# Reworked hand-over from the attention layers to the FFN: batched mean-row broadcast, earlier first chunk, new PSUM bank plan

A Trainium2 kernel in raw Bass, reviewed for correctness before it was run.

## The reference

~~~python
import numpy as np
import jax
import jax.numpy as jnp
def _softmax(x, axis=-1):
    return jax.nn.softmax(x, axis=axis)
def _gelu(x):
    return jax.nn.gelu(x, approximate=True)
def _silu(x):
    return jax.nn.silu(x)
def _sigmoid(x):
    return jax.nn.sigmoid(x)
def _layernorm(x, axis=-1, eps=1e-05):
    m = jnp.mean(x, axis=axis, keepdims=True)
    v = jnp.var(x, axis=axis, keepdims=True)
    return (x - m) / jnp.sqrt(v + eps)
def _scatter_add(tgt, idx, src, axis=0):
    return tgt.at[idx].add(src)
def _segment_sum(src, seg, n):
    return jax.ops.segment_sum(src, seg, n)
kernel_name = 'mk_seq_postln_d1_jaxref_r8_9871b7'
def setup_inputs(seed: int=0):
    np.random.seed(seed)
    _w = jnp.asarray
    def _L0_attn_setup():
        import jax, jax.numpy as jnp
        import numpy as np
        N_LAYER = 12
        N_HEAD = 16
        N_EMBD = 128
        key = jax.random.key(seed)
        k0, k1, k2 = jax.random.split(key, 3)
        B, T, C = (4, 256, N_EMBD)
        inputs_embeds = jax.random.normal(k0, (B, T, C), dtype=jnp.float32)
        Wqkv = jax.random.normal(k1, (N_LAYER, 3 * C, C), dtype=jnp.float32) * 0.0002
        bqkv = jnp.zeros((N_LAYER, 3 * C), dtype=jnp.float32)
        Wproj = jax.random.normal(k2, (N_LAYER, C, C), dtype=jnp.float32) * 0.0002
        bproj = jnp.zeros((N_LAYER, C), dtype=jnp.float32)
        return {'inputs_embeds': inputs_embeds, 'Wqkv': Wqkv, 'bqkv': bqkv, 'Wproj': Wproj, 'bproj': bproj}
    _L0_attn_in = _L0_attn_setup()
    def _L0_ffn_setup():
        import jax, jax.numpy as jnp
        import numpy as np
        DIM = 128
        HIDDEN = 384
        SCALE = 1.0 / 127.0
        def _dequant(w_int, dtype):
            return w_int.astype(dtype) * jnp.asarray(SCALE, dtype)
        key = jax.random.key(seed)
        k_x, k_g, k_u, k_d = jax.random.split(key, 4)
        x = jax.random.normal(k_x, (4, 256, DIM), dtype=jnp.float32)
        w_gate = jax.random.randint(k_g, (HIDDEN, DIM), -127, 128, dtype=jnp.int32)
        w_up = jax.random.randint(k_u, (HIDDEN, DIM), -127, 128, dtype=jnp.int32)
        w_down = jax.random.randint(k_d, (DIM, HIDDEN), -127, 128, dtype=jnp.int32)
        return {'x': x, 'w_gate': w_gate, 'w_up': w_up, 'w_down': w_down}
    _L0_ffn_in = _L0_ffn_setup()
    _d = {'L0_attn_inputs_embeds': _L0_attn_in['inputs_embeds'], 'L0_attn_Wqkv': _L0_attn_in['Wqkv'], 'L0_attn_bqkv': _L0_attn_in['bqkv'], 'L0_attn_Wproj': _L0_attn_in['Wproj'], 'L0_attn_bproj': _L0_attn_in['bproj'], 'L0_ffn_w_gate': _L0_ffn_in['w_gate'], 'L0_ffn_w_up': _L0_ffn_in['w_up'], 'L0_ffn_w_down': _L0_ffn_in['w_down']}
    _x0 = _d['L0_attn_inputs_embeds']
    _d['L0_attn_inputs_embeds'] = jax.random.normal(jax.random.fold_in(jax.random.key(seed), 1), (16, 256, 128), dtype=_x0.dtype)
    del _x0
    return _d
def reference(L0_attn_inputs_embeds, L0_attn_Wqkv, L0_attn_bqkv, L0_attn_Wproj, L0_attn_bproj, L0_ffn_w_gate, L0_ffn_w_up, L0_ffn_w_down):
    def _L0_attn_ref(inputs_embeds, Wqkv, bqkv, Wproj, bproj):
        import jax, jax.numpy as jnp
        import numpy as np
        N_LAYER = 12
        N_HEAD = 16
        N_EMBD = 128
        B, T, C = inputs_embeds.shape
        H = N_HEAD
        D = C // H
        scale = 1.0 / np.sqrt(D).astype(np.float32)
        x = inputs_embeds
        for i in range(N_LAYER):
            qkv = x @ Wqkv[i].T + bqkv[i]
            q, k, v = jnp.split(qkv, 3, axis=-1)
            q = q.reshape(B, T, H, D).transpose(0, 2, 1, 3)
            k = k.reshape(B, T, H, D).transpose(0, 2, 1, 3)
            v = v.reshape(B, T, H, D).transpose(0, 2, 1, 3)
            att = jnp.einsum('bhqd,bhkd->bhqk', q, k) * scale
            y = jnp.einsum('bhqk,bhkd->bhqd', att, v)
            y = y.transpose(0, 2, 1, 3).reshape(B, T, C)
            x = y @ Wproj[i].T + bproj[i] + x
        return x
    def _L0_ffn_ref(x, w_gate, w_up, w_down):
        import jax, jax.numpy as jnp
        import numpy as np
        DIM = 128
        HIDDEN = 384
        SCALE = 1.0 / 127.0
        def _dequant(w_int, dtype):
            return w_int.astype(dtype) * jnp.asarray(SCALE, dtype)
        wg = _dequant(w_gate, x.dtype)
        wu = _dequant(w_up, x.dtype)
        wd = _dequant(w_down, x.dtype)
        gate = jnp.einsum('bsd,hd->bsh', x, wg)
        up = jnp.einsum('bsd,hd->bsh', x, wu)
        h = jax.nn.silu(gate) * up
        return jnp.einsum('bsh,dh->bsd', h, wd)
    x = L0_attn_inputs_embeds
    x = _layernorm(x + _L0_attn_ref(x, L0_attn_Wqkv, L0_attn_bqkv, L0_attn_Wproj, L0_attn_bproj), axis=-1)
    x = _layernorm(x + _L0_ffn_ref(x, L0_ffn_w_gate, L0_ffn_w_up, L0_ffn_w_down), axis=-1)
    return x
_drawn_inputs = setup_inputs
def setup_inputs(seed=0):
    import zlib
    import numpy as np
    out = dict(_drawn_inputs(seed))
    spreads = {'L0_attn_bqkv': (0.0, 0.8), 'L0_attn_bproj': (0.0, 0.1)}
    factors = {'L0_attn_Wqkv': 8.0, 'L0_attn_Wproj': 8.0}
    for name, (base, spread) in spreads.items():
        noise = np.random.default_rng([zlib.crc32(name.encode()), seed]).standard_normal(out[name].shape)
        drawn = base * np.exp(spread * noise) if base else spread * noise
        out[name] = jnp.asarray(drawn.astype(out[name].dtype))
    for name, factor in factors.items():
        out[name] = (out[name] * factor).astype(out[name].dtype)
    return out
~~~

## The kernel before

This version passed the check below.

Parts that the change does not touch are left out, as marked.

~~~python
from contextlib import ExitStack
import numpy as np
import concourse.bass as bass
from concourse import mybir
F32 = mybir.dt.float32
F32R = mybir.dt.float32r
I32 = mybir.dt.int32
ALU = mybir.AluOpType
ACT = mybir.ActivationFunctionType
AX_X = mybir.AxisListType.X
P = 128
LAYERS = 12
BATCHES = 16
T = 256
HEADS = 16
HEAD = P // HEADS
QUAD = 32
QUADS = P // QUAD
GROUPS = 4
GB = BATCHES // GROUPS
PAIRS = BATCHES // 2
HIDDEN = 384
HC = HIDDEN // P
TILES = BATCHES * T // P
CT = 4
CHUNKS = TILES // CT
EPS = 1e-5
WARM_START = 7
LOW_LAYER = 2
SCALE_ATT = float(np.float32(1.0) / np.sqrt(np.float32(HEAD)))
SCALE_W = float(np.float32(1.0 / 127.0))
WQ, WK, WV, WP = 0, QUADS * P, (QUADS + 1) * P, (QUADS + 2) * P
BQ = (QUADS + 3) * P
BK, BV, BP = BQ + QUAD, BQ + QUAD + P, BQ + QUAD + 2 * P
WCOLS = BP + 1
C_ID, C_PROJ, C_BLK, C_HOT = 0, P, 2 * P, 2 * P + QUAD
C_ONE = C_HOT + GB
CCOLS = C_ONE + 1
S_H, S_B, S_MU, SCOLS = 0, P, 2 * P, 2 * P + 2
def build(nc, x_tok, x_chan, weights, ffn_weights, consts, out):
    x_v = x_tok.rearrange("p (t c) -> p t c", t=TILES)
    out_v = out.rearrange("(n t p) c -> n p t c", p=P, t=CT)
    with ExitStack() as ctx:
        def sb(name, shape, dt=F32):
            return ctx.enter_context(nc.sbuf_tensor(name, shape, dt))
        def sem(name):
            return ctx.enter_context(nc.semaphore(name))
        ps = ctx.enter_context(nc.psum_tensor("ps", [P, 8, 512], F32))
        WARM_BANK = 7
        HALF_BANKS = (slice(0, 4), slice(4, 8))
        GK_BANKS = (2, 3, 0, 1)
        ROWS_BANK = 6
        M_BANKS = (6, 7, 4, 5)
        H_BANKS = (0, 1, 4, 5)
        SHIFT_BANK = 3
        PAIR_BANKS = (slice(2, 4), slice(6, 8), slice(0, 2), slice(4, 6))
        A_BANKS = (0, 1, 2, 3)
        NUB_BANKS = (5, 6, 7, 6)
        Z_BANK, HT_BANK, DOWN_BANK = 4, 5, 6
        GATE_BANKS, UP_BANKS = (0, 2, 7), (1, 3, 0)
        cst = sb("cst", [P, CCOLS])
        ident = cst[:, C_ID:C_ID + P]
        project = cst[:, C_PROJ:C_PROJ + P]
        blk = cst[:, C_BLK:C_BLK + QUAD]
        one_hot = cst[:, C_HOT:C_HOT + GB]
        xt = sb("xt", [P, TILES, P + 1])
        xchan = sb("xchan", [P, BATCHES * T])
        gram_raw = sb("gram_raw", [P, BATCHES, P + 1])
        gram = sb("gram", [P, BATCHES, P])
        state_hi = sb("state_hi", [P, BATCHES, SCOLS], F32R)
        state_lo = sb("state_lo", [P, BATCHES, SCOLS], F32R)
        state_hi_f = state_hi[:].bitcast(F32)
# ... lines 73 to 96 left out
        fw_int = sb("fw_int", [P, 3 * HIDDEN], I32)
        wd_mean = sb("wd_mean", [P, HC])
        low_most = sb("low_most", [P, 1])
        low_flag = sb("low_flag", [1, 1], I32)
        wp_mean = sb("wp_mean", [P, 1])
        wp_cent = sb("wp_cent", [P, P])
        nu_part = sb("nu_part", [P, BATCHES])
        silu_first = sb("silu_first", [P, 1])
        xc = sb("xc", [P, 2, CT * P])
        z = sb("z", [P, 2, CT, P])
        sq = sb("sq", [P, CT, P])
        var1 = sb("var1", [P, CT])
        ve1 = sb("ve1", [P, CT])
# ... lines 110 to 170 left out
        u_done = sem("u_done")
        b_hi_ready = sem("b_hi_ready")
        b_lo_ready = sem("b_lo_ready")
        bsum_ready = sem("bsum_ready")
        wp_chain = sem("wp_chain")
        nu_part_ready = sem("nu_part_ready")
        nub_done = sem("nub_done")
        nub_ready = sem("nub_ready")
        a_done = sem("a_done")
        a_ready = sem("a_ready")
        xc_ready = sem("xc_ready")
        z_done = sem("z_done")
        z_ready = sem("z_ready")
# ... lines 184 to 200 left out
        block = ctx.enter_context(nc.Block())
        def group(tile, g):
            return tile[:, GB * g:GB * (g + 1), :]
        def loop(eng, count):
            return nc.Fori(0, count, engines=(eng.engine,), hint_back_edge=True)
        def every_layer(layer):
            for k in range(LAYERS):
                layer(k % 2, lambda per, count, k=k: per * k + count, k == LAYERS - 1, k == 0)
        def products(k):
            return ps[:, k, :].rearrange("p (b c) -> p b c", b=GB)
        def one_product(k, b):
            return ps[:, k, P * (b % GB):P * (b % GB + 1)]
        def mu_column(b):
            return means[:, QUAD * (b // GB) + b % GB:QUAD * (b // GB) + b % GB + 1]
        def by_group(part):
            return part.rearrange("p (g b) k -> p g k b", b=GB)
        def s_banks(h):
            return ps[:, HALF_BANKS[h], 0:2 * P]
        def n_banks(h):
            return ps[:, HALF_BANKS[h], 2 * P:4 * P]
        def pair_banks(e):
# ... lines 222 to 226 left out
        def _(sp):
# ... lines 228 to 230 left out
            sp.dma_start(w[:, 0, :], weights[0]).then_inc(w_in[0], 16)
            sp.dma_start(cst[:, :], consts).then_inc(cst_in, 16)
            for i in range(1, PAIRS, 2):
                sp.wait_ge(x_in[i], 16)
# ... lines 235 to 237 left out
            for k in range(LAYERS - 2):
                sp.wait_ge(n_done, 2 * k + 2)
                sp.wait_ge(shift_ready, k + 1)
                sp.dma_start(w[:, k % 2, :], weights[k + 2]).then_inc(w_in[k % 2], 16)
            for c in range(CHUNKS - 1):
# ... lines 243 to 248 left out
                             o[:, (CHUNKS - 1) * CT * P:].rearrange("p (t c) -> p t c", t=CT)[:, halves[h], :]).then_inc(out_done, 16)
            sp.wait_ge(out_done, 16 * (CHUNKS + 1))
        @block.gpsimd
        def _(pool):
            nc.gpsimd.memset(shift[:, :, :], 0.0).then_inc(zeros_set, 1)
            nc.gpsimd.memset(means[:, :], 0.0).then_inc(zeros_set, 1)
            nc.gpsimd.memset(state_lo_f[:, :, S_B:SCOLS], 0.0).then_inc(b_lo_ready, PAIRS)
            nc.gpsimd.memset(minus_half[:, :], -0.5).then_inc(o_ready, 1)
            def centre(c, slot):
                nc.gpsimd.tensor_tensor(
                    xc[:, slot, :].rearrange("p (b t) -> p b t", b=2),
                    xchan[:, bass.ds(c * (CT * P), CT * P)].rearrange("p (b t) -> p b t", b=2),
                    neg_mu0[:, bass.ds(c * 2, 2)].unsqueeze(2).to_broadcast([P, 2, T]), ALU.add).then_inc(xc_ready, 1)
            def layer(s, at, last, first):
                if last:
                    pool.wait_ge(b_lo_ready, at(PAIRS, PAIRS))
                    pool.wait_ge(kdiag_ready, at(1, 1))
                    for g in range(GROUPS):
                        nc.gpsimd.tensor_tensor(group(bsum, g), state_hi_f[:, GB * g:GB * (g + 1), S_B:S_B + P],
                                                state_lo_f[:, GB * g:GB * (g + 1), S_B:S_B + P],
                                                ALU.add).then_inc(bsum_ready, 1)
                    return
                for g in range(GROUPS):
                    pool.wait_ge(step_hi_ready, at(GROUPS, g + 1))
                    nc.gpsimd.tensor_tensor(group(step_lo, g), group(step, g), group(step_hi_f, g),
                                            ALU.subtract).then_inc(step_lo_ready, 1)
                if at(1, 0) == 1:
                    pool.wait_ge(ffn_chain, 2)
                    nc.gpsimd.tensor_tensor(wgu_lo[:, :], fw[:, 0:2 * HIDDEN], wgu_hi[:, :].bitcast(F32),
                                            ALU.subtract).then_inc(ffn_w_ready, 1)
                    pool.wait_ge(xchan_in, 16)
                    pool.wait_ge(means_ready, 2)
                    centre(0, 0)
                    centre(1, 1)
            every_layer(layer)
            def rstd(n, ve, ve_ready, r, r_ready):
                pool.wait_ge(ve_ready, n + 1)
                nc.gpsimd.tensor_tensor(r[:, :], ve[:, :], minus_half[:, :], ALU.pow).then_inc(r_ready, 1)
            def rstd1_part(n):
                rstd(n, ve1, ve1_ready, rstd1, rstd1_ready)
            def norm2(n):
                rstd(n, ve2, ve2_ready, rstd2, rstd2_ready)
                pool.wait_ge(rstd2_ready, n + 1)
                nc.gpsimd.tensor_tensor(
                    o[:, bass.ds(n * (CT * P), CT * P)].rearrange("p (t c) -> p t c", t=CT), y[:, :, :],
                    rstd2[:, :].unsqueeze(2).to_broadcast([P, CT, P]), ALU.mult).then_inc(o_ready, 1)
            def chunk(c, slot, ahead=4):
                if ahead >= 2:
                    pool.wait_ge(h1_ready, (c + 1) * CT + CT)
                    rstd1_part(c + 2)
                if ahead > 0:
                    norm2(c)
                if ahead >= 4:
                    pool.wait_ge(z_done, c + 3)
                    centre(c + 4, slot)
            pool.wait_ge(o_ready, 1)
            rstd1_part(0)
            pool.wait_ge(z_done, 1)
            centre(2, 0)
            pool.wait_ge(h1_ready, CT)
            rstd1_part(1)
            pool.wait_ge(z_done, 2)
            centre(3, 1)
            for c in range(CHUNKS):
                chunk(c, c % 2, CHUNKS - 1 - c)
            for h in range(2):
                pool.wait_ge(ve2_ready, CHUNKS + h)
                nc.gpsimd.tensor_tensor(rstd2[:, halves[h]], ve2[:, halves[h]], minus_half[:, halves[h]], ALU.pow).then_inc(rstd2_ready, 1)
        @block.scalar
        def _(act):
            per = TILES // PAIRS
            for i in range(1, PAIRS, 2):
                act.dma_start(xt[:, per * i:per * (i + 1), :], x_v[:, per * i:per * (i + 1), :]).then_inc(x_in[i], 16)
            act.wait_ge(warm_set, 1)
            nc.scalar.activation(silu_first[:, :], warm[:, 0:1], ACT.Silu)
            for pair in range(PAIRS):
                act.wait_ge(gram_done, pair + 1)
                nc.scalar.mul(gram_raw[:, 2 * pair:2 * pair + 2, :],
                              ps[:, pair, 0:2 * (P + 1)].rearrange("p (b c) -> p b c", b=2), 1.0 / T).then_inc(gram_copied, 1)
            def layer(s, at, last, first):
                for g in range(GROUPS):
                    act.wait_ge(gk_done, at(GROUPS, g + 1))
                    nc.scalar.copy(group(gk, g), products(GK_BANKS[g])).then_inc(gk_ready, 1)
                for h in range(2):
                    act.wait_ge(s_done, at(2, h + 1))
                    nc.scalar.copy(s_rows[:, h, 0:2, :], s_banks(h)[:, 0:2, :]).then_inc(s_low_half_ready, 1)
                if last:
                    return
                def step_high(g):
                    act.wait_ge(step_ready, at(GROUPS, g + 1))
                    nc.scalar.copy(group(step_hi, g), group(step, g)).then_inc(step_hi_ready, 1)
                def h_high(g):
                    act.wait_ge(h_done, at(GROUPS, g + 1))
                    nc.scalar.copy(state_hi[:, GB * g:GB * (g + 1), S_H:S_H + P],
                                   products(H_BANKS[g])).then_inc(h_hi_ready, 1)
                step_high(0)
                step_high(1)
# ... lines 346 to 351 left out
                for e in range(PAIRS):
                    two = pair_banks(e)
                    act.wait_ge(u_done, at(PAIRS, e + 1))
                    nc.scalar.copy(gram[:, 2 * e:2 * e + 2, :], ps[:, two, 0:P]).then_inc(gram_ready, 1)
                    nc.scalar.copy(state_hi[:, 2 * e:2 * e + 2, S_B:S_B + P], ps[:, two, P:2 * P]).then_inc(b_hi_ready, 1)
                    if first and e == 4:
                        act.wait_ge(fw_in, 16)
                        nc.scalar.copy(fw[:, 0:2 * HIDDEN], fw_int[:, 0:2 * HIDDEN]).then_inc(ffn_chain, 1)
                if first:
                    nc.scalar.mul(fw[:, 2 * HIDDEN:], fw_int[:, 2 * HIDDEN:], SCALE_W).then_inc(wd_scaled, 1)
                    act.wait_ge(ffn_chain, 1)
                    nc.scalar.copy(wgu_hi[:, :], fw[:, 0:2 * HIDDEN]).then_inc(ffn_chain, 1)
            every_layer(layer)
            def nub_copy(g):
                act.wait_ge(nub_done, g + 1)
                nc.scalar.copy(group(nu_b, g), products(NUB_BANKS[g])).then_inc(nub_ready, 1)
            def norm1(n, slot):
                act.wait_ge(rstd1_ready, n + 1)
                if not isinstance(n, int) or n:
                    act.wait_ge(y_ready, n)
                for t in range(CT):
                    nc.scalar.activation(h1[:, slot, t, :], z[:, slot, t, :], ACT.Copy, scale=rstd1[:, t:t + 1])\
                        .then_inc(h1_ready, 1)
            def ht_copy(n):
                act.wait_ge(ht_done, n + 1)
                nc.scalar.copy(ht_hi[:, :], ps[:, HT_BANK, :]).then_inc(ht_hi_ready, 1)
            def gate(n, j):
                act.wait_ge(gate_done, n * HC + (j + 1))
                nc.scalar.activation(sg[:, j, :], ps[:, GATE_BANKS[j], :], ACT.Silu, scale=SCALE_W).then_inc(silu_ready, 1)
            def chunk(c, slot, last=False):
                gate(c, 0)
                if not last:
                    norm1(c + 1, 1 - slot)
                gate(c, 1)
                gate(c, 2)
                if not last:
                    ht_copy(c + 1)
            nub_copy(0)
            nub_copy(1)
            norm1(0, 0)
            nub_copy(2)
            ht_copy(0)
            nub_copy(3)
            for c in range(CHUNKS):
                chunk(c, c % 2, last=c == CHUNKS - 1)
        @block.vector
        def _(dve):
            nc.vector.memset(warm[:, :], 0.0).then_inc(warm_set, 1)
            dve.wait_ge(cst_in, 16)
            nc.vector.tensor_copy(state_hi[:, :, S_B:S_B + P], ident.unsqueeze(1).to_broadcast([P, BATCHES, P])).then_inc(b_set, 1)
            nc.vector.memset(var1[:, :], 0.0).then_inc(hid_ready, HC)
            dve.wait_ge(gram_copied, PAIRS)
            dve.wait_ge(zeros_set, 2)
            nc.vector.tensor_copy(means_by_group, gram_raw[:, :, P].rearrange("p (g b) -> p g b", b=GB).unsqueeze(2)
                                  .to_broadcast([P, GROUPS, 2, GB])).then_inc(mu_ready, PAIRS)
            nc.vector.tensor_copy(mu0[:, :], gram_raw[:, :, P]).then_inc(means_ready, 1)
            nc.vector.tensor_scalar(neg_mu0[:, :], gram_raw[:, :, P], -1.0, None, ALU.mult).then_inc(means_ready, 1)
            dve.wait_ge(mu_ready, PAIRS)
            dve.wait_ge(b_set, 1)
            dve.wait_ge(b_lo_ready, PAIRS)
            def layer(s, at, last, first):
                dve.wait_ge(w_in[s], at(8, 16 - 8 * s))
                dve.wait_ge(mean_done, at(1, 1))
                nc.vector.tensor_tensor(rows[:, :], ps[:, ROWS_BANK, 0:2 * P], w[:, s, BK:BK + 2 * P],
                                        ALU.add).then_inc(rows_ready, 1)
                dve.wait_ge(rows_ready, at(1, 1))
                nc.vector.tensor_tensor(kdiag[:, :, :], rows[:, 0:P].unsqueeze(1).to_broadcast([P, GB, P]),
                                        one_hot.unsqueeze(2).to_broadcast([P, GB, P]), ALU.mult).then_inc(kdiag_ready, 1)
                if s == 1 and at(1, 0) == 1:
                    dve.wait_ge(wd_scaled, 1)
                    nc.vector.tensor_reduce(wd_mean[:, :], wd, AX_X, ALU.add).then_inc(wd_summed, 1)
                    dve.wait_ge(wd_summed, 1)
                    nc.vector.tensor_scalar(wd_mean[:, :], wd_mean[:, :], 1.0 / P, None, ALU.mult).then_inc(wd_meaned, 1)
                    dve.wait_ge(wd_meaned, 1)
                    nc.vector.tensor_tensor(wd, wd, wd_mean[:, :].unsqueeze(2).to_broadcast([P, HC, P]),
                                            ALU.subtract).then_inc(ffn_w_ready, 1)
                if at(1, 0) == LOW_LAYER:
                    dve.wait_ge(ffn_w_ready, 2)
                    nc.vector.tensor_reduce(low_most[:, :], wgu_lo[:].bitcast(F32), AX_X, ALU.max,
                                            apply_absolute_value=True).then_inc(low_most_ready, 1)
                if at(1, 0) == LAYERS - 2:
                    dve.wait_ge(w_in[1 - s], 16 * LAYERS // 2)
                    nc.vector.tensor_reduce(wp_mean[:, :], w[:, 1 - s, WP:WP + P], AX_X, ALU.add).then_inc(wp_chain, 1)
                    dve.wait_ge(wp_chain, 1)
                    nc.vector.tensor_scalar(wp_mean[:, :], wp_mean[:, :], 1.0 / P, None, ALU.mult).then_inc(wp_chain, 1)
                    dve.wait_ge(wp_chain, 2)
                    nc.vector.tensor_scalar(wp_cent[:, :], w[:, 1 - s, WP:WP + P], wp_mean[:, :], None,
# ... lines 439 to 444 left out
                def take_blocks(g):
                    dve.wait_ge(m_done, at(GROUPS, g + 1))
                    nc.vector.tensor_tensor(group(mt, g), ps[:, M_BANKS[g], 0:P].rearrange("p (b i) -> p b i", b=GB),
                                            blk.unsqueeze(1).to_broadcast([P, GB, QUAD]), ALU.mult).then_inc(m_ready, 1)
                def take_s(h):
                    dve.wait_ge(s_done, at(2, h + 1))
                    nc.vector.tensor_copy(s_rows[:, h, 2:4, :], s_banks(h)[:, 2:4, :]).then_inc(s_high_half_ready, 1)
                def add_identity(g):
                    if g % 2 == 0:
                        dve.wait_ge(n_done, at(2, g // 2 + 1))
                    j = g % 2
                    nc.vector.tensor_tensor(group(step, g), n_banks(g // 2)[:, :, P * j:P * (j + 1)],
                                            (project if last else ident).unsqueeze(1).to_broadcast([P, GB, P]),
                                            ALU.add).then_inc(step_ready, 1)
                for g in range(GROUPS):
                    take_blocks(g)
                take_s(0)
                take_s(1)
                dve.wait_ge(m_ready, at(GROUPS, GROUPS))
                nc.vector.tensor_tensor(bqp[:, :, :], mt[:, :, :],
                                        w[:, s, BQ:BQ + QUAD].unsqueeze(1).to_broadcast([P, BATCHES, QUAD]),
                                        ALU.mult).then_inc(bqp_ready, 1)
                dve.wait_ge(bqp_ready, at(1, 1))
                nc.vector.tensor_reduce(mbq[:, :], bqp[:, :, :], AX_X, ALU.add).then_inc(mbq_ready, 1)
                for h in range(2):
                    add_identity(2 * h)
                    add_identity(2 * h + 1)
                def take_shift():
                    dve.wait_ge(shift_done, at(1, 1))
                    if at(1, 0) == LOW_LAYER:
                        nc.vector.tensor_scalar(low_flag[:, :], ps[0:1, SHIFT_BANK, BATCHES:BATCHES + 1], 1.0, None,
                                                ALU.min).then_inc(low_flag_ready, 1)
                    nc.vector.tensor_scalar(shift[:, :, 0], ps[:, SHIFT_BANK, 0:BATCHES], w[:, s, BP:BP + 1], None,
                                            ALU.add).then_inc(shift_ready, 1)
                if last:
                    take_shift()
                    return
                for g in range(GROUPS):
                    if g == 1:
                        take_shift()
                    dve.wait_ge(h_hi_ready, at(GROUPS, g + 1))
                    nc.vector.tensor_tensor(state_lo[:, GB * g:GB * (g + 1), S_H:S_H + P], products(H_BANKS[g]),
                                            state_hi_f[:, GB * g:GB * (g + 1), S_H:S_H + P],
                                            ALU.subtract).then_inc(h_lo_ready, 1)
                dve.wait_ge(shift_ready, at(1, 1))
                for e in range(PAIRS):
                    two = pair_banks(e)
                    dve.wait_ge(b_hi_ready, at(PAIRS, e + 1))
                    place = 2 * (e % 2)
                    nc.vector.tensor_tensor(means_by_group[:, e // 2, :, place:place + 2],
                                            ps[:, two, S_MU:SCOLS].rearrange("p b k -> p k b"),
                                            shift[:, 2 * e:2 * e + 2, :].rearrange("p b k -> p k b"),
                                            ALU.add).then_inc(mu_ready, 1)
                    nc.vector.tensor_tensor(state_lo[:, 2 * e:2 * e + 2, S_B:S_B + P], ps[:, two, P:2 * P],
                                            state_hi_f[:, 2 * e:2 * e + 2, S_B:S_B + P],
                                            ALU.subtract).then_inc(b_lo_ready, 1)
            every_layer(layer)
            dve.wait_ge(shift_ready, LAYERS)
            nc.vector.tensor_tensor(nu_part[:, :], shift[:, :, 0], mu0[:, :], ALU.add).then_inc(nu_part_ready, 1)
            def a_part(g):
                dve.wait_ge(a_done, g + 1)
                nc.vector.tensor_tensor(group(a_cent, g), products(A_BANKS[g]),
                                        project.unsqueeze(1).to_broadcast([P, GB, P]), ALU.add).then_inc(a_ready, 1)
            a_part(0)
            a_part(1)
            def z_part(c, n, slot):
                dve.wait_ge(z_done, n + 1)
                nc.vector.tensor_tensor(
                    z[:, slot].rearrange("p (b t) c -> p b t c", b=2),
                    ps[:, Z_BANK, :].rearrange("p (b t c) -> p b t c", b=2, t=2),
                    nu_b[:, bass.ds(c * 2, 2), :].unsqueeze(2).to_broadcast([P, 2, 2, P]), ALU.add).then_inc(z_ready, 1)
            def var_part(n, tile, ready, y_first, square, var, var_ready, ve, ve_ready):
                dve.wait_ge(ready, n + y_first)
                for t in range(CT):
                    nc.vector.tensor_tensor_reduce(out=square[:, t, :], in0=tile[:, t, :], in1=tile[:, t, :], scale=1.0,
                                                   scalar=0.0, op0=ALU.mult, op1=ALU.add,
                                                   accum_out=var[:, t:t + 1]).then_inc(var_ready, 1)
                dve.wait_ge(var_ready, n * CT + CT)
                nc.vector.tensor_scalar(ve[:, :], var[:, :], 1.0 / P, EPS, ALU.mult, ALU.add).then_inc(ve_ready, 1)
            def var1_part(n, slot):
                var_part(n, z[:, slot], z_ready, 1, sq, var1, var1_ready, ve1, ve1_ready)
            def ht_part(n):
                dve.wait_ge(ht_hi_ready, n + 1)
                nc.vector.tensor_tensor(ht_lo[:, :], ps[:, HT_BANK, :], ht_hi[:, :].bitcast(F32),
                                        ALU.subtract).then_inc(ht_lo_ready, 1)
            def hid_part(n, j):
                dve.wait_ge(silu_ready, n * HC + (j + 1))
                dve.wait_ge(up_done, n * HC + (j + 1))
                nc.vector.scalar_tensor_tensor(hid[:, j, :], ps[:, UP_BANKS[j], :], SCALE_W, sg[:, j, :],
                                               ALU.mult, ALU.mult).then_inc(hid_ready, 1)
            def y_part(n, slot):
                dve.wait_ge(down_done, n + 1)
                dve.wait_ge(o_ready, n + 1)
                nc.vector.tensor_tensor(y[:, :, :], ps[:, DOWN_BANK, :].rearrange("p (t c) -> p t c", t=CT), h1[:, slot],
                                        ALU.add).then_inc(y_ready, 1)
            def chunk(c, slot, ahead=2):
                for j in range(HC):
                    hid_part(c, j)
# ... lines 543 to 549 left out
                    return
                y_part(c, slot)
                var_part(c, y, y_ready, 2, sq2, var2, var2_ready, ve2, ve2_ready)
            dve.wait_ge(nub_ready, 1)
            z_part(0, 0, 0)
            var1_part(0, 0)
            z_part(1, 1, 1)
            dve.wait_ge(rstd1_ready, 1)
            var1_part(1, 1)
            a_part(2)
            a_part(3)
            ht_part(0)
            dve.wait_ge(nub_ready, GROUPS)
            nc.vector.memset(var2[:, :], 0.0).then_inc(y_ready, 1)
            for c in range(CHUNKS):
                chunk(c, c % 2, CHUNKS - 1 - c)
            last_slot, parts = 1, [range(CT)[part] for part in halves]
            for h in range(2):
                dve.wait_ge(down_done, CHUNKS + h)
                if h == 0:
                    dve.wait_ge(o_ready, CHUNKS)
                nc.vector.tensor_tensor(y[:, halves[h], :], down_half(h), h1[:, last_slot, halves[h]], ALU.add).then_inc(y_ready, 1)
                dve.wait_ge(y_ready, CHUNKS + 1 + h)
                for t in parts[h]:
# ... lines 574 to 576 left out
                dve.wait_ge(var2_ready, (CHUNKS - 1) * CT + parts[h][-1] + 1)
                nc.vector.tensor_scalar(ve2[:, halves[h]], var2[:, halves[h]], 1.0 / P, EPS, ALU.mult, ALU.add).then_inc(ve2_ready, 1)
            for h in range(2):
                dve.wait_ge(rstd2_ready, CHUNKS + h)
                nc.vector.tensor_tensor(
                    o[:, (CHUNKS - 1) * CT * P:].rearrange("p (t c) -> p t c", t=CT)[:, halves[h], :], y[:, halves[h], :],
                    rstd2[:, halves[h]].unsqueeze(2).to_broadcast([P, CT // 2, P]), ALU.mult).then_inc(o_ready, 1)
        @block.tensor
        def _(pe):
# ... lines 586 to 594 left out
            for pair in range(PAIRS):
# ... lines 596 to 601 left out
                last.then_inc(gram_done, 1)
            def shift_stage(s, n, low=False):
                if low:
                    pe.wait_ge(low_most_ready, 1)
# ... lines 606 to 614 left out
            def layer(s, at, last_layer, first):
# ... lines 616 to 686 left out
                for g in range(GROUPS):
                    if g == 2:
                        shift_stage(s, at(1, 1), at(1, 0) == LOW_LAYER)
                    pe.wait_ge(step_ready, at(GROUPS, 2 * (g // 2) + 2))
                    for b in range(GB * g, GB * (g + 1)):
                        last = nc.tensor.matmul(one_product(H_BANKS[g], b), gram_raw[:, b, 0:P] if first else gram[:, b, :],
# ... lines 693 to 695 left out
                for e in range(PAIRS):
                    two = pair_banks(e)
                    if e % 2 == 0:
                        pe.wait_ge(h_lo_ready, at(GROUPS, e // 2 + 1))
                        pe.wait_ge(step_lo_ready, at(GROUPS, e // 2 + 1))
                    if e == 0:
                        pe.wait_ge(shift_ready, at(1, 1))
                    if e == 3:
                        pe.wait_ge(h_lo_ready, at(GROUPS, GROUPS))
                    if e >= 4:
                        pe.wait_ge(b_lo_ready, at(PAIRS, PAIRS + e - 3))
# ... lines 707 to 711 left out
            every_layer(layer)
            def a_stage(g):
                pe.wait_ge(bsum_ready, g + 1)
                pe.wait_ge(step_ready, GROUPS * (LAYERS - 1) + 2 * (g // 2) + 2)
                for b in range(GB * g, GB * (g + 1)):
                    last = nc.tensor.matmul(one_product(A_BANKS[g], b), bsum[:, b, :], step[:, b, :], start=True, stop=True)
                last.then_inc(a_done, 1)
            def nub_stage(g):
                for b in range(GB * g, GB * (g + 1)):
                    nc.tensor.matmul(one_product(NUB_BANKS[g], b), mu_column(b).to_broadcast([P, P]), step[:, b, :],
                                     start=True, stop=False)
                    last = nc.tensor.matmul(one_product(NUB_BANKS[g], b), nu_part[:, b:b + 1].to_broadcast([P, P]), project,
                                            start=False, stop=True)
                last.then_inc(nub_done, 1)
            def z_stage(c, n, slot):
                pe.wait_ge(xc_ready, n + 1)
                for t in range(CT):
                    last = nc.tensor.matmul(
                        ps[:, Z_BANK, P * t:P * (t + 1)], xc[:, slot, P * t:P * (t + 1)],
                        a_cent[:, bass.ds(c * 2 + t // 2, 1), :].rearrange("p a c -> p (a c)"), start=True, stop=True)
                last.then_inc(z_done, 1)
            def ht_stage(n, slot):
                for t in range(CT):
                    pe.wait_ge(h1_ready, n * CT + (t + 1))
                    last = nc.tensor.transpose(ps[:, HT_BANK, P * t:P * (t + 1)], h1[:, slot, t, :], ident)
                last.then_inc(ht_done, 1)
            def gate_stage(n, j, low):
                for part, bank, done in ((0, GATE_BANKS[j], gate_done), (1, UP_BANKS[j], up_done)):
                    if part == 1 and j == HC - 1:
# ... lines 741 to 747 left out
                    else:
                        nc.tensor.matmul(ps[:, bank, :], wgu_hi[:, col], ht_hi[:, :], start=True, stop=False)
                        nc.tensor.matmul(ps[:, bank, :], wgu_hi[:, col], ht_lo[:, :], start=False, stop=True)\
                            .then_inc(done, 1)
            def down_stage(n, last_chunk=False):
                pe.wait_ge(y_ready, n + 1)
                first, final = ((0, CT // 2), (CT // 2 - 1, CT - 1)) if last_chunk else ((0,), (CT - 1,))
# ... lines 755 to 757 left out
                        bank = HT_BANK if last_chunk and t >= CT // 2 else DOWN_BANK
                        last = nc.tensor.matmul(ps[:, bank, P * t:P * (t + 1)], hid[:, j, P * t:P * (t + 1)],
                                                wd[:, j, :], start=j == 0 and t in first, stop=j == HC - 1 and t in final)
                        if last_chunk and j == HC - 1 and t == CT // 2 - 1:
                            last.then_inc(down_done, 1)
                last.then_inc(down_done, 1)
            a_stage(0)
            a_stage(1)
            shift_stage(1, LAYERS)
            a_stage(2)
            pe.wait_ge(nu_part_ready, 1)
            nub_stage(0)
            pe.wait_ge(a_ready, 1)
            z_stage(0, 0, 0)
            pe.wait_ge(step_ready, GROUPS * LAYERS)
            nub_stage(1)
            pe.wait_ge(z_ready, 1)
            z_stage(1, 1, 1)
            a_stage(3)
            nub_stage(2)
            pe.wait_ge(a_ready, 2)
            pe.wait_ge(nub_ready, 2)
            ht_stage(0, 0)
            nub_stage(3)
            pe.wait_ge(a_ready, GROUPS)
            pe.wait_ge(ffn_w_ready, 2)
            pe.wait_ge(nub_ready, 3)
            def chunk(c, slot, low, ahead=2):
                pe.wait_ge(ht_lo_ready, c + 1)
                for j in range(HC):
                    gate_stage(c, j, low)
                if ahead >= 1:
                    ht_stage(c + 1, 1 - slot)
                if ahead >= 2:
                    pe.wait_ge(z_ready, c + 2)
                    z_stage(c + 2, c + 2, slot)
                down_stage(c, last_chunk=ahead == 0)
            def chunks(low):
                if low:
                    with loop(pe, CHUNKS // 2 - 1) as i:
                        for s in range(2):
                            chunk(i * 2 + s, s, low)
                for c in range(CHUNKS - 2 if low else 0, CHUNKS):
                    chunk(c, c % 2, low, CHUNKS - 1 - c)
            with nc.If(low_part[0] == 0):
                chunks(False)
            with nc.Else():
                chunks(True)
def lay_out(x, wqkv, bqkv, wproj, bproj, w_gate, w_up, w_down):
    f = np.float32
    wts = np.empty((LAYERS, P, WCOLS), f)
    for r in range(QUADS):
        wts[:, :, WQ + P * r:WQ + P * (r + 1)] = np.tile(wqkv[:, QUAD * r:QUAD * (r + 1)], (1, QUADS, 1))
# ... lines 811 to 826 left out
    block = head[:, None] == (np.arange(P)[:, None] // QUAD * QUAD + np.arange(QUAD)) // HEAD
    cst[:, C_BLK:C_BLK + QUAD] = block * f(T * SCALE_ATT)
    for b in range(GB):
        cst[b::QUAD, C_HOT + b] = 1.0
        cst[GB + b::QUAD, C_HOT + b] = -1.0
    cst[:, C_ONE] = 1.0
    flat = x.reshape(BATCHES * T, P)
    x_tok = np.ones((P, TILES, P + 1), f)
    x_tok[:, :, 0:P] = flat.reshape(TILES, P, P).transpose(1, 0, 2)
    return {
        "x_tok": x_tok.reshape(P, TILES * (P + 1)),
        "x_chan": np.ascontiguousarray(flat.T),
        "weights": wts,
# ... lines 840 to 842 left out
def kernel(L0_attn_inputs_embeds, L0_attn_Wqkv, L0_attn_bqkv, L0_attn_Wproj, L0_attn_bproj,
# ... lines 844 to 850 left out
    args = [nc.dram_tensor(n, a.shape, mybir.dt.from_np(a.dtype), kind="ExternalInput").ap() for n, a in arrays.items()]
    args.append(nc.dram_tensor("out", (BATCHES * T, P), F32, kind="ExternalOutput").ap())
# ... lines 853 to 856 left out
~~~

## The change

The change shortens the stretch between the last attention layer and the first FFN chunk. The last layer now interleaves the shift, the `nu_part` columns and the first centred A group with the remaining identity additions, so chunk 0's z can start early, using `nub_first` for batches 0 and 1 alone. The other broadcast rows come from one batched product, `nu_rows`, which a one-hot mask (`nu_own`) and four K=32 matmuls against `own_rows` then spread over all partitions. Banks are reassigned and the waits before chunk 0 are split so that the first gates wait only for what they overwrite.

~~~diff
--- before.py
+++ after.py
@@ -34,9 +34,10 @@
 BK, BV, BP = BQ + QUAD, BQ + QUAD + P, BQ + QUAD + 2 * P
 WCOLS = BP + 1
 C_ID, C_PROJ, C_BLK, C_HOT = 0, P, 2 * P, 2 * P + QUAD
 C_ONE = C_HOT + GB
-CCOLS = C_ONE + 1
+C_OWN = C_ONE + 1
+CCOLS = C_OWN + 1
 S_H, S_B, S_MU, SCOLS = 0, P, 2 * P, 2 * P + 2
 def build(nc, x_tok, x_chan, weights, ffn_weights, consts, out):
     x_v = x_tok.rearrange("p (t c) -> p t c", t=TILES)
     out_v = out.rearrange("(n t p) c -> n p t c", p=P, t=CT)
@@ -53,17 +54,20 @@
         M_BANKS = (6, 7, 4, 5)
         H_BANKS = (0, 1, 4, 5)
         SHIFT_BANK = 3
         PAIR_BANKS = (slice(2, 4), slice(6, 8), slice(0, 2), slice(4, 6))
-        A_BANKS = (0, 1, 2, 3)
-        NUB_BANKS = (5, 6, 7, 6)
+        A_BANKS = (0, 1, 1, 6)
+        NUB_FIRST_BANK, NU_ROWS_BANK = 2, 6
+        NUB_BANKS = (0, 2, 3, 7)
+        Z_FIRST_BANK = 3
         Z_BANK, HT_BANK, DOWN_BANK = 4, 5, 6
         GATE_BANKS, UP_BANKS = (0, 2, 7), (1, 3, 0)
         cst = sb("cst", [P, CCOLS])
         ident = cst[:, C_ID:C_ID + P]
         project = cst[:, C_PROJ:C_PROJ + P]
         blk = cst[:, C_BLK:C_BLK + QUAD]
         one_hot = cst[:, C_HOT:C_HOT + GB]
+        own_rows = cst[:, C_OWN:C_OWN + 1]
         xt = sb("xt", [P, TILES, P + 1])
         xchan = sb("xchan", [P, BATCHES * T])
         gram_raw = sb("gram_raw", [P, BATCHES, P + 1])
         gram = sb("gram", [P, BATCHES, P])
@@ -99,9 +103,10 @@
         low_most = sb("low_most", [P, 1])
         low_flag = sb("low_flag", [1, 1], I32)
         wp_mean = sb("wp_mean", [P, 1])
         wp_cent = sb("wp_cent", [P, P])
-        nu_part = sb("nu_part", [P, BATCHES])
+        nu_part = sb("nu_part", [P, GROUPS * QUAD])
+        nu_own = sb("nu_own", [P, GB, P])
         silu_first = sb("silu_first", [P, 1])
         xc = sb("xc", [P, 2, CT * P])
         z = sb("z", [P, 2, CT, P])
         sq = sb("sq", [P, CT, P])
@@ -173,8 +178,10 @@
         b_lo_ready = sem("b_lo_ready")
         bsum_ready = sem("bsum_ready")
         wp_chain = sem("wp_chain")
         nu_part_ready = sem("nu_part_ready")
+        nu_rows_done = sem("nu_rows_done")
+        nu_own_ready = sem("nu_own_ready")
         nub_done = sem("nub_done")
         nub_ready = sem("nub_ready")
         a_done = sem("a_done")
         a_ready = sem("a_ready")
@@ -211,8 +218,12 @@
         def one_product(k, b):
             return ps[:, k, P * (b % GB):P * (b % GB + 1)]
         def mu_column(b):
             return means[:, QUAD * (b // GB) + b % GB:QUAD * (b // GB) + b % GB + 1]
+        def nu_column(b):
+            return nu_part[:, QUAD * (b // GB) + b % GB:QUAD * (b // GB) + b % GB + 1]
+        def z_bank(n):
+            return Z_FIRST_BANK if isinstance(n, int) and n == 0 else Z_BANK
         def by_group(part):
             return part.rearrange("p (g b) k -> p g k b", b=GB)
         def s_banks(h):
             return ps[:, HALF_BANKS[h], 0:2 * P]
@@ -251,8 +262,9 @@
         @block.gpsimd
         def _(pool):
             nc.gpsimd.memset(shift[:, :, :], 0.0).then_inc(zeros_set, 1)
             nc.gpsimd.memset(means[:, :], 0.0).then_inc(zeros_set, 1)
+            nc.gpsimd.memset(nu_part[:, :], 0.0).then_inc(zeros_set, 1)
             nc.gpsimd.memset(state_lo_f[:, :, S_B:SCOLS], 0.0).then_inc(b_lo_ready, PAIRS)
             nc.gpsimd.memset(minus_half[:, :], -0.5).then_inc(o_ready, 1)
             def centre(c, slot):
                 nc.gpsimd.tensor_tensor(
@@ -304,12 +316,12 @@
             pool.wait_ge(o_ready, 1)
             rstd1_part(0)
             pool.wait_ge(z_done, 1)
             centre(2, 0)
+            pool.wait_ge(z_done, 2)
+            centre(3, 1)
             pool.wait_ge(h1_ready, CT)
             rstd1_part(1)
-            pool.wait_ge(z_done, 2)
-            centre(3, 1)
             for c in range(CHUNKS):
                 chunk(c, c % 2, CHUNKS - 1 - c)
             for h in range(2):
                 pool.wait_ge(ve2_ready, CHUNKS + h)
@@ -362,10 +374,13 @@
                     act.wait_ge(ffn_chain, 1)
                     nc.scalar.copy(wgu_hi[:, :], fw[:, 0:2 * HIDDEN]).then_inc(ffn_chain, 1)
             every_layer(layer)
             def nub_copy(g):
-                act.wait_ge(nub_done, g + 1)
-                nc.scalar.copy(group(nu_b, g), products(NUB_BANKS[g])).then_inc(nub_ready, 1)
+                if g == 0:
+                    act.wait_ge(nub_done, 2)
+                    nc.scalar.copy(nu_b[:, 2:GB, :], products(NUB_BANKS[0])[:, 2:GB, :]).then_inc(nub_ready, 1)
+                else:
+                    nc.scalar.copy(group(nu_b, g), products(NUB_BANKS[g])).then_inc(nub_ready, 1)
             def norm1(n, slot):
                 act.wait_ge(rstd1_ready, n + 1)
                 if not isinstance(n, int) or n:
                     act.wait_ge(y_ready, n)
@@ -379,20 +394,23 @@
                 act.wait_ge(gate_done, n * HC + (j + 1))
                 nc.scalar.activation(sg[:, j, :], ps[:, GATE_BANKS[j], :], ACT.Silu, scale=SCALE_W).then_inc(silu_ready, 1)
             def chunk(c, slot, last=False):
                 gate(c, 0)
+                if c == 0:
+                    gate(c, 1)
                 if not last:
                     norm1(c + 1, 1 - slot)
-                gate(c, 1)
+                if c:
+                    gate(c, 1)
                 gate(c, 2)
                 if not last:
                     ht_copy(c + 1)
-            nub_copy(0)
-            nub_copy(1)
+            act.wait_ge(nub_done, 1)
+            nc.scalar.copy(nu_b[:, 0:2, :], products(NUB_FIRST_BANK)[:, 0:2, :]).then_inc(nub_ready, 1)
             norm1(0, 0)
-            nub_copy(2)
             ht_copy(0)
-            nub_copy(3)
+            for g in range(GROUPS):
+                nub_copy(g)
             for c in range(CHUNKS):
                 chunk(c, c % 2, last=c == CHUNKS - 1)
         @block.vector
         def _(dve):
@@ -400,16 +418,25 @@
             dve.wait_ge(cst_in, 16)
             nc.vector.tensor_copy(state_hi[:, :, S_B:S_B + P], ident.unsqueeze(1).to_broadcast([P, BATCHES, P])).then_inc(b_set, 1)
             nc.vector.memset(var1[:, :], 0.0).then_inc(hid_ready, HC)
             dve.wait_ge(gram_copied, PAIRS)
-            dve.wait_ge(zeros_set, 2)
+            dve.wait_ge(zeros_set, 3)
             nc.vector.tensor_copy(means_by_group, gram_raw[:, :, P].rearrange("p (g b) -> p g b", b=GB).unsqueeze(2)
                                   .to_broadcast([P, GROUPS, 2, GB])).then_inc(mu_ready, PAIRS)
             nc.vector.tensor_copy(mu0[:, :], gram_raw[:, :, P]).then_inc(means_ready, 1)
             nc.vector.tensor_scalar(neg_mu0[:, :], gram_raw[:, :, P], -1.0, None, ALU.mult).then_inc(means_ready, 1)
             dve.wait_ge(mu_ready, PAIRS)
             dve.wait_ge(b_set, 1)
             dve.wait_ge(b_lo_ready, PAIRS)
+            def a_part(g):
+                dve.wait_ge(a_done, g + 1)
+                nc.vector.tensor_tensor(group(a_cent, g), products(A_BANKS[g]),
+                                        project.unsqueeze(1).to_broadcast([P, GB, P]), ALU.add).then_inc(a_ready, 1)
+            def nu_columns():
+                dve.wait_ge(shift_ready, LAYERS)
+                nc.vector.tensor_tensor(nu_part[:, :].rearrange("p (g r) -> p g r", r=QUAD)[:, :, 0:GB],
+                                        shift[:, :, 0].rearrange("p (g b) -> p g b", b=GB),
+                                        mu0[:, :].rearrange("p (g b) -> p g b", b=GB), ALU.add).then_inc(nu_part_ready, 1)
             def layer(s, at, last, first):
                 dve.wait_ge(w_in[s], at(8, 16 - 8 * s))
                 dve.wait_ge(mean_done, at(1, 1))
                 nc.vector.tensor_tensor(rows[:, :], ps[:, ROWS_BANK, 0:2 * P], w[:, s, BK:BK + 2 * P],
@@ -465,11 +492,13 @@
                                         w[:, s, BQ:BQ + QUAD].unsqueeze(1).to_broadcast([P, BATCHES, QUAD]),
                                         ALU.mult).then_inc(bqp_ready, 1)
                 dve.wait_ge(bqp_ready, at(1, 1))
                 nc.vector.tensor_reduce(mbq[:, :], bqp[:, :, :], AX_X, ALU.add).then_inc(mbq_ready, 1)
-                for h in range(2):
-                    add_identity(2 * h)
-                    add_identity(2 * h + 1)
+                add_identity(0)
+                add_identity(1)
+                if not last:
+                    add_identity(2)
+                    add_identity(3)
                 def take_shift():
                     dve.wait_ge(shift_done, at(1, 1))
                     if at(1, 0) == LOW_LAYER:
                         nc.vector.tensor_scalar(low_flag[:, :], ps[0:1, SHIFT_BANK, BATCHES:BATCHES + 1], 1.0, None,
@@ -477,8 +506,12 @@
                     nc.vector.tensor_scalar(shift[:, :, 0], ps[:, SHIFT_BANK, 0:BATCHES], w[:, s, BP:BP + 1], None,
                                             ALU.add).then_inc(shift_ready, 1)
                 if last:
                     take_shift()
+                    nu_columns()
+                    add_identity(2)
+                    a_part(0)
+                    add_identity(3)
                     return
                 for g in range(GROUPS):
                     if g == 1:
                         take_shift()
@@ -498,21 +531,13 @@
                     nc.vector.tensor_tensor(state_lo[:, 2 * e:2 * e + 2, S_B:S_B + P], ps[:, two, P:2 * P],
                                             state_hi_f[:, 2 * e:2 * e + 2, S_B:S_B + P],
                                             ALU.subtract).then_inc(b_lo_ready, 1)
             every_layer(layer)
-            dve.wait_ge(shift_ready, LAYERS)
-            nc.vector.tensor_tensor(nu_part[:, :], shift[:, :, 0], mu0[:, :], ALU.add).then_inc(nu_part_ready, 1)
-            def a_part(g):
-                dve.wait_ge(a_done, g + 1)
-                nc.vector.tensor_tensor(group(a_cent, g), products(A_BANKS[g]),
-                                        project.unsqueeze(1).to_broadcast([P, GB, P]), ALU.add).then_inc(a_ready, 1)
-            a_part(0)
-            a_part(1)
             def z_part(c, n, slot):
                 dve.wait_ge(z_done, n + 1)
                 nc.vector.tensor_tensor(
                     z[:, slot].rearrange("p (b t) c -> p b t c", b=2),
-                    ps[:, Z_BANK, :].rearrange("p (b t c) -> p b t c", b=2, t=2),
+                    ps[:, z_bank(n), :].rearrange("p (b t c) -> p b t c", b=2, t=2),
                     nu_b[:, bass.ds(c * 2, 2), :].unsqueeze(2).to_broadcast([P, 2, 2, P]), ALU.add).then_inc(z_ready, 1)
             def var_part(n, tile, ready, y_first, square, var, var_ready, ve, ve_ready):
                 dve.wait_ge(ready, n + y_first)
                 for t in range(CT):
@@ -552,15 +577,20 @@
                 var_part(c, y, y_ready, 2, sq2, var2, var2_ready, ve2, ve2_ready)
             dve.wait_ge(nub_ready, 1)
             z_part(0, 0, 0)
             var1_part(0, 0)
+            dve.wait_ge(nu_rows_done, 1)
+            nc.vector.tensor_tensor(nu_own[:, :, :], products(NU_ROWS_BANK),
+                                    one_hot.unsqueeze(2).to_broadcast([P, GB, P]), ALU.mult).then_inc(nu_own_ready, 1)
+            a_part(1)
+            a_part(2)
+            ht_part(0)
+            dve.wait_ge(nub_ready, 2)
             z_part(1, 1, 1)
             dve.wait_ge(rstd1_ready, 1)
             var1_part(1, 1)
-            a_part(2)
             a_part(3)
-            ht_part(0)
-            dve.wait_ge(nub_ready, GROUPS)
+            dve.wait_ge(nub_ready, 1 + GROUPS)
             nc.vector.memset(var2[:, :], 0.0).then_inc(y_ready, 1)
             for c in range(CHUNKS):
                 chunk(c, c % 2, CHUNKS - 1 - c)
             last_slot, parts = 1, [range(CT)[part] for part in halves]
@@ -715,20 +745,35 @@
                 pe.wait_ge(step_ready, GROUPS * (LAYERS - 1) + 2 * (g // 2) + 2)
                 for b in range(GB * g, GB * (g + 1)):
                     last = nc.tensor.matmul(one_product(A_BANKS[g], b), bsum[:, b, :], step[:, b, :], start=True, stop=True)
                 last.then_inc(a_done, 1)
-            def nub_stage(g):
-                for b in range(GB * g, GB * (g + 1)):
-                    nc.tensor.matmul(one_product(NUB_BANKS[g], b), mu_column(b).to_broadcast([P, P]), step[:, b, :],
+            def nub_first():
+                for b in range(2):
+                    nc.tensor.matmul(one_product(NUB_FIRST_BANK, b), mu_column(b).to_broadcast([P, P]), step[:, b, :],
                                      start=True, stop=False)
-                    last = nc.tensor.matmul(one_product(NUB_BANKS[g], b), nu_part[:, b:b + 1].to_broadcast([P, P]), project,
+                    last = nc.tensor.matmul(one_product(NUB_FIRST_BANK, b), nu_column(b).to_broadcast([P, P]), project,
                                             start=False, stop=True)
+                last.then_inc(nub_done, 1)
+            def nu_rows():
+                nc.tensor.matmul(products(NU_ROWS_BANK), nu_part[:, :], project.unsqueeze(1).to_broadcast([P, GB, P]),
+                                 start=True, stop=False)
+                for g in range(GROUPS):
+                    r = slice(QUAD * g, QUAD * (g + 1))
+                    last = nc.tensor.matmul(ps[r, NU_ROWS_BANK, :].rearrange("p (b c) -> p b c", b=GB), means[:, r],
+                                            group(step, g), start=False, stop=True)
+                last.then_inc(nu_rows_done, 1)
+            def nub_stage():
+                pe.wait_ge(nu_own_ready, 1)
+                for g in range(GROUPS):
+                    r = slice(QUAD * g, QUAD * (g + 1))
+                    last = nc.tensor.matmul(products(NUB_BANKS[g]), own_rows[r, :].to_broadcast([QUAD, P]),
+                                            nu_own[r, :, :], start=True, stop=True)
                 last.then_inc(nub_done, 1)
             def z_stage(c, n, slot):
                 pe.wait_ge(xc_ready, n + 1)
                 for t in range(CT):
                     last = nc.tensor.matmul(
-                        ps[:, Z_BANK, P * t:P * (t + 1)], xc[:, slot, P * t:P * (t + 1)],
+                        ps[:, z_bank(n), P * t:P * (t + 1)], xc[:, slot, P * t:P * (t + 1)],
                         a_cent[:, bass.ds(c * 2 + t // 2, 1), :].rearrange("p a c -> p (a c)"), start=True, stop=True)
                 last.then_inc(z_done, 1)
             def ht_stage(n, slot):
                 for t in range(CT):
@@ -760,41 +805,48 @@
                                                 wd[:, j, :], start=j == 0 and t in first, stop=j == HC - 1 and t in final)
                         if last_chunk and j == HC - 1 and t == CT // 2 - 1:
                             last.then_inc(down_done, 1)
                 last.then_inc(down_done, 1)
+            pe.wait_ge(step_ready, GROUPS * (LAYERS - 1) + 2)
+            shift_stage(1, LAYERS)
             a_stage(0)
-            a_stage(1)
-            shift_stage(1, LAYERS)
-            a_stage(2)
             pe.wait_ge(nu_part_ready, 1)
-            nub_stage(0)
+            nub_first()
             pe.wait_ge(a_ready, 1)
             z_stage(0, 0, 0)
             pe.wait_ge(step_ready, GROUPS * LAYERS)
-            nub_stage(1)
-            pe.wait_ge(z_ready, 1)
+            nu_rows()
+            a_stage(1)
+            nub_stage()
+            pe.wait_ge(a_ready, 2)
+            a_stage(2)
+            ht_stage(0, 0)
             z_stage(1, 1, 1)
             a_stage(3)
-            nub_stage(2)
-            pe.wait_ge(a_ready, 2)
+            pe.wait_ge(ffn_w_ready, 2)
+            pe.wait_ge(a_ready, 3)
             pe.wait_ge(nub_ready, 2)
-            ht_stage(0, 0)
-            nub_stage(3)
-            pe.wait_ge(a_ready, GROUPS)
-            pe.wait_ge(ffn_w_ready, 2)
-            pe.wait_ge(nub_ready, 3)
             def chunk(c, slot, low, ahead=2):
                 pe.wait_ge(ht_lo_ready, c + 1)
                 for j in range(HC):
+                    if j == 1 and not low and c == 0:
+                        pe.wait_ge(nub_ready, 1 + GROUPS)
                     gate_stage(c, j, low)
-                if ahead >= 1:
+                z_first = not low and c == 0
+                if ahead >= 1 and not z_first:
                     ht_stage(c + 1, 1 - slot)
                 if ahead >= 2:
                     pe.wait_ge(z_ready, c + 2)
                     z_stage(c + 2, c + 2, slot)
+                if z_first:
+                    ht_stage(c + 1, 1 - slot)
+                if not low and c == 0:
+                    pe.wait_ge(a_ready, GROUPS)
                 down_stage(c, last_chunk=ahead == 0)
             def chunks(low):
                 if low:
+                    pe.wait_ge(nub_ready, 1 + GROUPS)
+                    pe.wait_ge(a_ready, GROUPS)
                     with loop(pe, CHUNKS // 2 - 1) as i:
                         for s in range(2):
                             chunk(i * 2 + s, s, low)
                 for c in range(CHUNKS - 2 if low else 0, CHUNKS):
@@ -829,8 +881,10 @@
     for b in range(GB):
         cst[b::QUAD, C_HOT + b] = 1.0
         cst[GB + b::QUAD, C_HOT + b] = -1.0
     cst[:, C_ONE] = 1.0
+    for b in range(GB):
+        cst[b::QUAD, C_OWN] = 1.0
     flat = x.reshape(BATCHES * T, P)
     x_tok = np.ones((P, TILES, P + 1), f)
     x_tok[:, :, 0:P] = flat.reshape(TILES, P, P).transpose(1, 0, 2)
     return {
~~~

## The check

The check is the build for the chip, then a run in the instruction-level simulator with its race detector on. The run must end, and the outputs must be finite and agree with the reference within bounds. The ways it can end:

A. it passes
B. a data race: two accesses to the same memory (SBUF, PSUM or DRAM) that nothing orders, a PSUM bank conflict among them
C. a semaphore race: a wait that different increments can meet, or an increment or clear that is not ordered with a wait and can change what the wait sees
D. deadlock or hang: instructions wait on each other for ever, whether the build finds the cycle, the simulator stops, or the run times out
E. NaN or inf turns up in an output or on the way
F. wrong values: finite, but they differ from the reference by more than the check allows
G. a read of memory that was never written or still holds another tile's data, or an access out of bounds
H. the build refuses the kernel: no space, an operand or instruction that the hardware rules do not allow, or a check of the builder such as low-precision accumulation
I. the chip stops the program with an error

## The review, before the run

The riskiest part is PSUM reuse in the tail, so each bank was followed in turn.

- Bank 0: `a_stage(0)` writes and `a_part(0)` reads. `nub_stage` g=0 follows `pe.wait_ge(a_ready, 1)`. ACT's `nub_copy(0)` reads it, and gate j=0 follows `pe.wait_ge(nub_ready, 2)`.
- Bank 1: `a_stage(1)` is read by `a_part(1)`. `a_stage(2)` follows `pe.wait_ge(a_ready, 2)`, and up j=0 follows `pe.wait_ge(a_ready, 3)`.
- Bank 2: ACT's first copy gives `nub_ready` 1, which DVE awaits before `z_part(0, 0, 0)`. `nu_own_ready` therefore covers that copy when `nub_stage` writes g=1. Gate j=1 waits for `nub_ready` 5.
- Bank 3: `shift_stage` follows the new wait for `step_ready` 46. `take_shift` is covered by `nu_part_ready`, because `nu_columns` waits for `shift_ready` 12. `z_stage(0)` comes next. `var1_part(0, 0)` waits for `z_ready` 1, so `nu_own_ready` proves `z_part(0)` finished before `nub_stage` g=2. This replaces the deleted `pe.wait_ge(z_ready, 1)`.
- Bank 6: `nu_rows` follows `step_ready` 48. `a_stage(3)` follows `nu_own_ready`, and `down_stage` follows `pe.wait_ge(a_ready, GROUPS)`.
- Banks 4, 5 and 7: `step_ready` 48 frees them. Gate j=2 in bank 7 is behind `nub_ready` 5.

The four K=32 row tiles of `nub_stage` go to four different banks (0, 2, 3, 7), so no two row tiles write one bank. The Trainium skill's PSUM page names two row tiles in one bank and quadrant as a collision.

Semaphore counts:
- `nub_done` reaches 2. `nub_ready` reaches 1 + 4 = 5, matching `1 + GROUPS`.
- `a_done` and `a_ready` reach 4. `zeros_set` reaches 3, matching the new DVE wait.
- `step_ready` reaches 46 after `add_identity(1)` and 48 after `add_identity(3)`.

Deadlock trace:
- `add_identity(1)` releases PE's shift and `a_stage(0)`.
- DVE's `take_shift`, `nu_columns`, `add_identity(2)` and `a_part(0)` release `nub_first` and `z_stage(0)`.
- `add_identity(3)` releases `nu_rows` and `a_stage(1)`. ACT's first copy lets DVE run z, var1 and `nu_own`, which releases `nub_stage`.
- Pool's `rstd1_part(0)` precedes its wait for `z_done` 2, so `norm1(0)`, `ht_stage(0)` and `z_stage(1)` can follow.
- ACT's `nub_copy` calls come after `ht_copy(0)`, and PE needs nothing from them before that point. No cycle is found.
- In chunk 0, `z_stage(2)` before `ht_stage(1)` needs only `z_ready` 2 and `xc_ready` 3, both independent of `ht_stage(1)`.

SBUF reuse: `centre(3, 1)` still waits for `z_done` 2. `rstd1_part(1)` still waits for four `h1_ready`, and `var1_part(1, 1)` for `rstd1_ready` 1.

Algebra:
- Row 32g+b of `nu_rows` is nu·project plus mean·step, with column b' of the mean part taken from batch 4g+b'. The mask keeps b' = b.
- Rows 32g+4..7 carry the second mean copy with factor −1 in `one_hot`, but `own_rows` is 1 only on rows 32g+0..3, so they drop out.
- Rows 32g+8..31 are zero, because `means` and `nu_part` are memset. The result equals the old `nu_b`.

Accumulation: the M=128 `start=True` matmul sets the written-bits of all four quadrants of bank 6. The four `start=False` matmuls then add, each in its own quadrant.

Shapes: every moving operand of `nu_rows` and `nub_stage` is 4×128 = 512 fp32 columns, one bank. Partition starts 0, 32, 64 and 96 are legal tile positions. `nu_columns` splits 16 columns into 4×4 consistently.

Dynamic path: `not low` short-circuits before any comparison of the register `c`, and `z_bank` guards with `isinstance`. The low branch takes both full waits first.

Least trust: code outside the view. `nu_own` adds 2 KiB per partition and `nu_part` 448 bytes, and the visible buffers already fill nearly half of the partition. A hidden alias, or a slice running to the end of `cst`, could also matter. The visible style (`BP:BP + 1`) argues against the slice. `cst` must start as zeros, since `one_hot` already relied on it.

Chances: A 84, B 5, C 1, D 3, E 1, F 2, G 1, H 3, I 0.

Forecast: A

## The result

The version passed the check. It also gave the right result on a Trainium2 chip.

## An earlier try

An earlier version of this change was refused by the build:

~~~text
ValueError: Cannot take boolean of RuntimeValue at compile time! Try & or | instead
  line 851, in chunks: chunk(i * 2 + s, s, low)
  line 839, in chunk: z_stage(c + 2, c + 2, slot)
  line 775, in z_stage: ps[:, z_bank(n), P * t:P * (t + 1)], xc[:, slot, P * t:P * (t + 1)],
  line 225, in z_bank: return Z_BANK if n else Z_FIRST_BANK
~~~

From that version to this one:

~~~diff
--- before.py
+++ after.py
@@ -216,19 +216,19 @@
         def products(k):
             return ps[:, k, :].rearrange("p (b c) -> p b c", b=GB)
         def one_product(k, b):
             return ps[:, k, P * (b % GB):P * (b % GB + 1)]
         def mu_column(b):
             return means[:, QUAD * (b // GB) + b % GB:QUAD * (b // GB) + b % GB + 1]
         def nu_column(b):
             return nu_part[:, QUAD * (b // GB) + b % GB:QUAD * (b // GB) + b % GB + 1]
         def z_bank(n):
-            return Z_BANK if n else Z_FIRST_BANK
+            return Z_FIRST_BANK if isinstance(n, int) and n == 0 else Z_BANK
         def by_group(part):
             return part.rearrange("p (g b) k -> p g k b", b=GB)
         def s_banks(h):
             return ps[:, HALF_BANKS[h], 0:2 * P]
         def n_banks(h):
             return ps[:, HALF_BANKS[h], 2 * P:4 * P]
         def pair_banks(e):
             return PAIR_BANKS[e % len(PAIR_BANKS)]
         halves = (slice(0, CT // 2), slice(CT // 2, CT))
~~~

## Why

The version passed and also gave the right result on a Trainium2 chip. Only one place is decided by a second run; the rest is argued from the lines.

**Bank choice in the dynamic loop.** The earlier try had `return Z_BANK if n else Z_FIRST_BANK`. The build refused it: "Cannot take boolean of RuntimeValue at compile time!". The path was `chunk(i * 2 + s, s, low)` into `z_stage(c + 2, c + 2, slot)`, where `n` is a register value. The line now is `isinstance(n, int) and n == 0`, which stops before `n` is compared. The bank is still right, because `n` is at least 2 in that loop. `not low and c == 0` likewise tests the Python flag first. The reverse order was not run.

**Early start against the last layer.** Bank 3 belongs to the half that `add_identity(0)` and `add_identity(1)` read. `pe.wait_ge(step_ready, GROUPS * (LAYERS - 1) + 2)` waits for 46, which is reached after `add_identity(1)`, and it now precedes `shift_stage(1, LAYERS)`. Bank 6 lies in the other half, and `nu_rows` follows `step_ready` 48. A smaller count could let PE write a bank that DVE still reads, unless a wait on a line left out prevents it (not run).

**Bank 3, used three times before the first FFN products.**
- `shift_stage` writes it first. `take_shift` reads it before `nu_columns`, whose `nu_part_ready` PE awaits before `z_stage(0, 0, 0)`.
- The deleted `pe.wait_ge(z_ready, 1)` is replaced by a chain. `var1_part(0, 0)` waits for `z_ready` 1 before DVE issues the `nu_own` product, and `nub_stage` opens with `pe.wait_ge(nu_own_ready, 1)`. Moving `nu_own` ahead of `z_part(0, 0, 0)` on DVE would have broken that chain (not run).

**Other reuse.**
- Bank 1 holds `a_stage(1)`, then `a_stage(2)` after `a_ready` 2, then the first up product after `a_ready` 3.
- Bank 0 is freed by `nub_ready` 2; banks 2, 3 and 7 by `nub_ready` 1 + 4 = 5, awaited before gate j=1.
- Bank 6 goes to `a_stage(3)` after `nu_own_ready`, and to `down_stage` after `pe.wait_ge(a_ready, GROUPS)`.

**Numbers.** Row 32g+b of `nu_rows` holds nu·project plus mean·step for the four batches of group g, and `one_hot` keeps batch b. Rows 32g+4 to 32g+7 carry the factor -1, but `own_rows` is zero there.

The other rows of `nu_rows` are zero only because both `means` and `nu_part` are memset, with the wait raised to `zeros_set` 3. Without the new memset, unwritten columns are NaN in the simulator. Multiplying by a zero mask does not remove NaN.

**Accumulation.** One `start=True` matmul with 128 output rows opens all four quadrants of bank 6. Each `start=False` matmul then adds in its own quadrant. A second start in one of those quadrants would have dropped the nu term there, by the Trainium skill's PSUM page (not run).

**Not settled.** No run removes any of these waits, so none is shown to be necessary. Which arm of `nc.If(low_part[0] == 0)` ran is not shown. The FFN weights are integers up to 127, so a zero low part, and with it `chunks(False)`, is likely. The other arm was built, but nothing shows it executed. Waits on lines left out, such as those inside `shift_stage`, are taken on trust.

## On a chip

The chip run came out right, so what a simulator pass leaves open was tried here for these inputs, though the branch that was not taken remains untried. The hardware point most exposed by this change is `nub_stage`, which uses four K=32 row tiles: the Trainium skill's PSUM page says that two row tiles writing one bank and quadrant raise an error, or give silently wrong sums at one or two columns. `NUB_BANKS = (0, 2, 3, 7)` keeps the four apart; nothing shown says whether the simulator would have caught a shared bank.

## The review in hindsight

The forecast was right, and two steps carried it. The first was following bank 3 past the deleted `pe.wait_ge(z_ready, 1)` and finding its replacement: `var1_part(0, 0)` waits for `z_ready` 1 before `nu_own` is issued. The second was "`z_bank` guards with `isinstance`", which is exactly the place where the earlier try was refused by the build.

The algebra was done row by row, including the -1 rows that `own_rows` drops. The review noted that the spare rows are zero because `means` and `nu_part` are memset. It did not say that a zero mask does not remove NaN.

One gap is real. The review closed the low branch with "takes both full waits first" but did not ask whether the check's integer weights ever select that branch, so it did not say how much of that code a pass would vouch for. Its SBUF worry could not be counted from the lines printed, and the build answered it.

## What to carry to other kernels

When a change deletes a wait, find the chain that now proves the same order and follow it through each engine's program order, as with `z_ready` here. When a helper called from both unrolled and dynamic loops starts to branch on its index, test the type or a Python flag before the value; the build refuses a boolean of a runtime value. When a matmul spreads masked rows, every row it contracts must be written and finite, since a zero mask does not remove NaN. Row tiles running side by side belong in different PSUM banks or quadrants.
